# A change to a kernel

A Trainium2 kernel in raw Bass. Each change is traced through the code before it is run; then its result is given, and at the end why.

## The inputs

From the reference program:

~~~python
kernel_name = 'mk_xattn_ffn_d2_seqx_r4_8c0225'
~~~

The reference program's inputs, by name, type and shape:

~~~text
x: float32 [8, 256, 512]
ctx_512: float32 [8, 256, 128]
L0_xattn_Wq: float32 [512, 512]
L0_xattn_Wkv_expand: float32 [1024, 128]
L0_xattn_Wout: float32 [512, 512]
L0_ffn_W1: float32 [2048, 512]
L0_ffn_W2: float32 [512, 2048]
L1_xattn_Wq: float32 [2048, 512]
L1_xattn_w_kc_q: float32 [16, 128, 384]
L1_xattn_w_kc_kv: float32 [16, 128, 128]
L1_xattn_W_qr: float32 [16, 384, 64]
L1_xattn_W_kr: float32 [16, 128, 64]
L1_xattn_Wo: float32 [512, 2048]
L1_ffn_router_w: float32 [8, 512]
L1_ffn_down_w: float32 [8, 16, 512]
L1_ffn_up_w: float32 [8, 512, 16]
~~~

## The kernel

This version passes the check below. Parts that the changes do not touch are left out, as marked.

~~~python
from contextlib import ExitStack
import concourse.bass as bass
from concourse import mybir
F32 = mybir.dt.float32
F32R = mybir.dt.float32r
BF16 = mybir.dt.bfloat16
U32 = mybir.dt.uint32
ALU = mybir.AluOpType
ACT = mybir.ActivationFunctionType
AX = mybir.AxisListType
P = 128
B, S, D = 8, 256, 512
# ... lines 13 to 19 left out
GROUPS = H0 // 4
# ... lines 21 to 23 left out
H1, R1 = 16, 64
PAIRS = H1 // 2
E, EI = 8, 16
G = E * EI
def products(pe, out, pairs, start=True, stop=True):
    last = None
    for n, (lh, ll, rh, rl) in enumerate(pairs):
        pe.matmul(out, ll, rh, start=start and n == 0, stop=False)
        pe.matmul(out, lh, rl, start=False, stop=False)
        last = pe.matmul(out, lh, rh, start=False, stop=stop and n == len(pairs) - 1)
    return last
def f32(ap):
    return ap.bitcast(F32)
# ... lines 37 to 44 left out
    def sb(self, name, shape, dt=F32):
        return self.stack.enter_context(self.nc.sbuf_tensor(f"{self.phase}_{name}", shape, dt))
    def ps(self, name, shape, dt=F32):
        return self.stack.enter_context(self.nc.psum_tensor(f"{self.phase}_{name}", shape, dt))
    def sem(self, name):
        return self.stack.enter_context(self.nc.semaphore(f"{self.phase}_{name}"))
# ... lines 51 to 59 left out
def tile_stats(dve, x_tile, stats, mean_var):
    dve.bn_stats(stats, x_tile)
    dve.drain()
    return dve.bn_aggr(mean_var, stats)
def inverse_deviations(nc, phase, mv, rstd, loads=()):
    with Memory(nc, phase) as m:
# ... lines 66 to 69 left out
        with m.block() as block:
# ... lines 71 to 75 left out
            def _(dve):
# ... lines 77 to 79 left out
                dve.drain()
                dve.tensor_tensor(sq[:, :], rstd[:, :], rstd[:, :], ALU.mult)
                dve.drain()
                dve.tensor_tensor(sq[:, :], sq[:, :], var[:, :], ALU.mult)
                dve.drain()
                dve.tensor_scalar(sq[:, :], sq[:, :], -0.5, 1.5, ALU.mult, ALU.add)
                dve.drain()
# ... lines 87 to 126 left out
def layer0_attention(nc, io, X, mv, rstd, ident, identb, store, w1_raw, w1_in):
    with Memory(nc, "a") as m:
# ... lines 129 to 132 left out
        with Memory(nc, "aw") as w:
# ... lines 134 to 141 left out
            with w.block() as block:
# ... lines 143 to 155 left out
                def _(act):
# ... lines 157 to 160 left out
                    for i, hi in enumerate((wq_h, wkv_h, wo_h)):
                        act.wait_ge(w_in[i], DMA)
                        act.activation(hi[:], raws[i], ACT.Copy).then_inc(split_hi, 1)
                @block.vector
                def _(dve):
                    los = ((wq_h, wq_l), (wkv_h, wkv_l), (wo_h, wo_l))
                    for g in range(TILES // XG):
# ... lines 168 to 170 left out
                        if g < len(los):
                            hi, lo = los[g]
                            dve.wait_ge(split_hi, g + 1)
                            dve.tensor_tensor(lo[:], raws[g], f32(hi[:]), ALU.subtract)
                    dve.drain()
# ... lines 176 to 182 left out
        qk_h, qk_l = m.sb("qk_h", [P, 2, GROUPS, S], F32R), m.sb("qk_l", [P, 2, GROUPS, S], F32R)
# ... lines 184 to 199 left out
        scored, maxed, exped, normed = m.sem("scored"), m.sem("maxed"), m.sem("exped"), m.sem("normed")
# ... lines 201 to 222 left out
        with m.block() as block:
            @block.sync
            def _(sp):
# ... lines 226 to 229 left out
                def stack(b, n_proj3, is_begin=False):
                    sp.wait_ge(work_free, n_proj3 + 1)
                    for j in range(4):
                        if not is_begin:
                            sp.wait_ge(scored, (b * 4 + j) * 2 + 2)
                        src = slice(32 * j, 32 * j + 32)
                        for r, (q, k) in enumerate(((qk_h, qk_h), (qk_l, qk_h), (qk_h, qk_l))):
                            dst = slice(32 * r, 32 * r + 32)
# ... lines 238 to 250 left out
            def _(pe):
                def scores(b, i):
# ... lines 253 to 259 left out
                    last.then_inc(scored, 1)
# ... lines 261 to 265 left out
                    last.then_inc(scored, 1)
# ... lines 267 to 281 left out
                def piece(step, n, bank, slot, nb, ready):
# ... lines 283 to 290 left out
                    elif kind == "proj":
# ... lines 292 to 294 left out
                        cols = slice(i * P, (i + 1) * P)
                        products(pe, out[:, 0:S], [(wq_h[:, c, cols], wq_l[:, c, cols], yT_h[:, c, :], yT_l[:, c, :])
                                                   for c in range(DC)])
                        last = products(pe, out[:, S:2 * S], [(wkv_h[:, cols], wkv_l[:, cols], cT_h[:, :], cT_l[:, :])])
                    elif kind == "v":
                        tok = slice(i * P, (i + 1) * P)
                        last = products(pe, out[:, :], [(cT_h[:, tok], cT_l[:, tok], wkv_h[:, D:2 * D], wkv_l[:, D:2 * D])])
                    elif kind == "pv":
# ... lines 303 to 305 left out
                        for h in range(4):
                            head = slice((4 * h + i) * HD0, (4 * h + i + 1) * HD0)
                            rows = slice(32 * h, 32 * h + 32)
                            pe.matmul(out[rows, 0:S], V[:, 0, head], pT[:, h, 0:S], start=True, stop=False,
                                      tile_position=(0, 32 * h))
                        pe.wait_ge(evac_dve, slot + 1)
                        for h in range(4):
                            head = slice((4 * h + i) * HD0, (4 * h + i + 1) * HD0)
                            rows = slice(32 * h, 32 * h + 32)
                            last = pe.matmul(out[rows, P:S], V[:, 1, head], pT[:, h, S:S + P], start=False, stop=True,
                                             tile_position=(0, 32 * h))
                    elif kind == "out":
                        if i == 0:
                            pe.wait_ge(work_free, ready)
                        tok = slice(i * P, (i + 1) * P)
                        last = products(pe, out[:, :], [(c_h[:, j, tok], c_l[:, j, tok], wo_h[:, j, :], wo_l[:, j, :])
# ... lines 322 to 351 left out
            def _(act):
                act.dma_start(w1_raw, io["w1"].rearrange("(c p) n -> p c n", p=P)).then_inc(w1_in, DMA)
                def split_context(nb, n_v1):
# ... lines 355 to 357 left out
                    act.activation(cT_h[:, :], ctx_raw[:, :], ACT.Copy).then_inc(ctx_hi, 1)
# ... lines 359 to 370 left out
                def copy_probs(slot):
                    act.wait_ge(turned, 2 * slot + 1)
                    act.activation(pT[:, :, 0:S], t_k0[:, :, :], ACT.Copy).then_inc(evac_act, 1)
                def split(step, n, bank, nb):
                    kind, i, out = kind_of(step), int(step.strip("'")[-1]), work[bank]
                    act.wait_ge(worked, n + 1)
                    if kind == "lnt":
                        hi = act.activation(yT_h[:, :, i * P:(i + 1) * P], out[:, :].rearrange("p (c t) -> p c t", c=DC),
                                            ACT.Copy)
                    elif kind == "proj":
# ... lines 381 to 383 left out
                        hi = act.activation(qk_h[:, :, i, :], out[:, :].rearrange("p (a t) -> p a t", a=2), ACT.Copy)
                    else:
                        hi = act.activation(c_h[:, i, :], out[:, 0:S], ACT.Copy)
                    hi.then_inc(work_hi, 1)
                def move_values(nb):
                    act.wait_ge(v_ready, 2 * (nb + 1))
                    act.activation(V[:], next_V[:], ACT.Copy).then_inc(v_moved, 1)
# ... lines 391 to 430 left out
            def _(dve):
                def normalise_y(nb):
                    for t in range(TPB):
                        tile = nb * TPB + t
                        dve.tensor_scalar(y[:, t, :], X[:, bass.ds(tile, 1), :].rearrange("p a d -> p (a d)"),
                                          mv[:, bass.ds(tile, 1), 0:1].rearrange("p a d -> p (a d)"),
                                          rstd[:, bass.ds(tile, 1)], ALU.subtract, ALU.mult).then_inc(y_ready, 1)
                def split_context(nb):
                    dve.wait_ge(ctx_hi, nb + 1)
                    dve.tensor_tensor(cT_l[:, :], ctx_raw[:, :], f32(cT_h[:, :]), ALU.subtract).then_inc(ctx_split, 1)
                def maxima(slot):
                    for part, src in enumerate((s_q0, s_q1)):
                        cols = neg_max[:, 4 * part:4 * part + 4]
                        dve.wait_ge(scored, 2 * slot + part + 1)
                        dve.tensor_reduce(cols, src[:, :, :], AX.X, ALU.max, negate=True)
                        dve.drain()
# ... lines 447 to 452 left out
                def normalise(slot, i):
                    dve.wait_ge(exped, 2 * slot + 2)
                    dve.reciprocal(inv1[:, :], sums[:, 4:8])
                    dve.drain()
# ... lines 457 to 463 left out
                def piece(step, n, n_hi, bank, nb):
                    kind, i, out = kind_of(step), int(step.strip("'")[-1]), work[bank]
                    if kind in SPLIT0:
# ... lines 467 to 470 left out
                        elif kind == "proj":
                            hi, lo = qk_h[:, :, i, :], qk_l[:, :, i, :]
# ... lines 473 to 475 left out
                        dve.tensor_tensor(lo, src, f32(hi), ALU.subtract).then_inc(work_free, 1)
                        return
                    dve.wait_ge(worked, n + 1)
                    if kind == "v":
# ... lines 480 to 482 left out
                        dve.drain().then_inc(v_ready, 1)
# ... lines 484 to 487 left out
                def new_stats(nb):
# ... lines 489 to 491 left out
                    dve.drain()
                    for i in range(TPB):
                        dve.bn_aggr(new_mv[:, i, :], stats[:, i, :])
                    dve.drain()
# ... lines 496 to 525 left out
                def end(at):
# ... lines 527 to 529 left out
                    dve.drain()
# ... lines 531 to 533 left out
def quantise_weights(nc, w1_raw, w2_raw, w1, w2, mean, w1_in, w2_in):
    with Memory(nc, "bw") as w:
# ... lines 536 to 542 left out
        with w.block() as block:
# ... lines 544 to 558 left out
            def _(dve):
                def sums(i):
# ... lines 561 to 563 left out
                    dve.drain()
# ... lines 565 to 568 left out
                    dve.drain()
                    dve.reciprocal(scale[:, i:i + 1], mean[:, i:i + 1])
                    dve.drain()
                for i in range(2):
                    sums(i)
                    for c in range(CH):
                        dve.tensor_scalar(raw[i][:, c, :], raw[i][:, c, :], scale[:, i:i + 1], 1.0, ALU.mult, ALU.min)
                        dve.drain()
                        dve.tensor_scalar(raw[i][:, c, :], raw[i][:, c, :], -1.0, MAGIC, ALU.max, ALU.add).then_inc(rounded, 1)
            @block.scalar
            def _(act):
                for i in range(2):
# ... lines 581 to 584 left out
                    for c in range(CH):
                        act.wait_ge(rounded, i * CH + c + 1)
                        act.activation(dst[i][:, c, :], raw[i][:, c, :], ACT.Copy, bias=-MAGIC)
def layer0_feed_forward(nc, io, X, mv, rstd, ident, identb, store, w1_raw, w1_in, ahead, ahead_in):
    with Memory(nc, "b") as m:
# ... lines 590 to 628 left out
        with m.block() as block:
# ... lines 630 to 672 left out
            def _(act):
                def step(t, par, at):
                    if has(at, 0):
                        for i in range(2):
                            act.wait_ge(h_turned, 2 * t + i + 1)
                            act.activation(hqT[:, i * HALF:(i + 1) * HALF, :], hT[:, i * HALF:(i + 1) * HALF, :], ACT.Copy
                                           ).then_inc(h_copied, 1)
                    if has(at, 1):
                        act.wait_ge(h_scaled, t + 2)
                        after(act, h_quant, t + 1)
                        act.activation(hr[:, :], h[1 - par][:, :], ACT.Copy, scale=q_scale[:, 1:2], bias=MAGIC
                                       ).then_inc(h_rounded, 1)
                    if has(at, 2):
                        for n in range(2):
                            act.wait_ge(upped, 2 * t + n + 5)
                            cols = slice(n * F // 2, (n + 1) * F // 2)
                            act.activation(h[par][:, cols], up[:, cols], ACT.Silu, scale=s1[:, par:par + 1]
                                           ).then_inc(silued, 1)
                    if has(at, 3):
                        act.wait_ge(x_turned, t + 4)
                        act.activation(xqT[:], xT[:], ACT.Copy).then_inc(x_copied, 1)
                all_steps(act, step)
            @block.vector
            def _(dve):
                def scales(i):
                    dve.drain()
                    dve.tensor_scalar(unit[:, i:i + 1], amax[:, i:i + 1], 1e-5, 1.0 / 127.0, ALU.max, ALU.mult)
                    dve.drain()
# ... lines 701 to 711 left out
                def quantise_tokens(t, par):
                    after(dve, x_turned, t - 1)
                    dve.tensor_scalar(y[:, :], X[:, bass.ds(t, 1), :].rearrange("p a d -> p (a d)"),
                                      mv[:, bass.ds(t, 1), 0:1].rearrange("p a d -> p (a d)"),
                                      rstd[:, bass.ds(t, 1)], ALU.subtract, ALU.mult)
                    dve.drain()
# ... lines 718 to 720 left out
                    dve.drain()
                    dve.tensor_scalar(yr[:, :], y[:, :], q_scale[:, 0:1], MAGIC, ALU.mult, ALU.add)
                    dve.drain()
# ... lines 724 to 728 left out
                def new_stats(t):
                    xt = X[:, bass.ds(t, 1), :].rearrange("p a d -> p (a d)")
                    tile_stats(dve, xt, stats[:, :], new_mv[:, :])
                    dve.drain()
                    dve.tensor_copy(mv[:, bass.ds(t, 1), :].rearrange("p a d -> p (a d)"), new_mv[:, :])
                def step(t, par, at):
# ... lines 735 to 742 left out
                    else:
                        dve.drain()
# ... lines 745 to 748 left out
                dve.drain()
                new_stats(TILES - 1)
def score_weights(nc, io, A_h, A_l, ahead, ahead_in, ident, loads):
    with Memory(nc, "cw") as w:
        wq, kcq, wqr, _ = ahead
        midT = w.sb("midT", [P, PAIRS, P])
        mid = w.sb("mid", [P, H1, R1])
        AT = w.sb("AT", [P, PAIRS, D])
# ... lines 757 to 762 left out
        with w.block() as block:
# ... lines 764 to 771 left out
            def _(pe):
                pe.wait_ge(ahead_in, 4 * DMA)
                for p in range(PAIRS):
                    out = banks[p // PB][:, p % PB * P:(p % PB + 1) * P]
                    for c in range(3):
                        for i in range(2):
                            last = pe.matmul(out[i * R1:(i + 1) * R1, :], wqr[:, 2 * p + i, c, :], kcq[:, 2 * p + i, c, :],
                                             start=c == 0, stop=c == 2, tile_position=(0, i * R1))
# ... lines 780 to 786 left out
                for p in range(PAIRS):
# ... lines 788 to 790 left out
                    for i in range(2):
                        last = pe.matmul(banks[2 + p % 2][i * R1:(i + 1) * R1, :], mid[:, 2 * p + i, :], wq[:, 2 * p + i, :],
                                         start=True, stop=True, tile_position=(0, i * R1))
# ... lines 794 to 804 left out
            def _(act):
                for g in range(2):
                    act.wait_ge(midT_made, g + 1)
                    act.activation(midT[:, g * PB:(g + 1) * PB, :], banks[g][:, :].rearrange("p (h r) -> p h r", h=PB),
                                   ACT.Copy).then_inc(midT_moved, 1)
                for g in range(2):
                    act.wait_ge(mid_made, g + 1)
                    act.activation(mid[:, 2 * g * PB:2 * (g + 1) * PB, :], turned[g][:, :].rearrange("p (h r) -> p h r", r=R1),
                                   ACT.Copy).then_inc(mid_moved, 1)
                for p in range(PAIRS):
                    act.wait_ge(AT_made, p + 1)
                    act.activation(AT[:, p, :], banks[2 + p % 2][:, :], ACT.Copy).then_inc(AT_moved, 1)
                for n in range(2 * DC):
                    act.wait_ge(A_made, n + 1)
                    act.activation(A_h[:, n % DC, n // DC * D:(n // DC + 1) * D], turned[2 + n % 2][:, :], ACT.Copy
                                   ).then_inc(A_hi, 1)
            @block.vector
            def _(dve):
                for n in range(2 * DC):
                    cols = slice(n // DC * D, (n // DC + 1) * D)
                    dve.wait_ge(A_hi, n + 1)
                    dve.tensor_tensor(A_l[:, n % DC, cols], turned[2 + n % 2][:, :], f32(A_h[:, n % DC, cols]),
                                      ALU.subtract).then_inc(A_lo, 1)
def value_weights(nc, io, kr_h, kr_l, VO_h, VO_l, kckv, wo, wo_in, rope_first):
    with Memory(nc, "cv") as w:
        kr = w.sb("kr", [P, H1 * R1])
        banks = [w.ps(f"bank{i}", [P, D]) for i in range(4)]
        kr_in, made, split_hi, split_lo, kr_hi = (
            w.sem("kr_in"), w.sem("made"), w.sem("split_hi"), w.sem("split_lo"), w.sem("kr_hi"))
        with w.block() as block:
            @block.sync
            def _(sp):
                sp.dma_start(kr[:], io["kr"]).then_inc(kr_in, DMA)
            @block.gpsimd
            def _(pool):
                rope_first(pool)
            @block.tensor
            def _(pe):
                pe.wait_ge(wo_in, DMA)
                for h in range(H1):
                    if h >= 4:
                        pe.wait_ge(split_lo, h - 3)
                    pe.matmul(banks[h % 4][:, :], kckv[:, h, :], wo[:, h, :], start=True, stop=True).then_inc(made, 1)
            @block.scalar
            def _(act):
                act.wait_ge(kr_in, DMA)
                act.activation(kr_h[:, :], kr[:, :], ACT.Copy).then_inc(kr_hi, 1)
                for h in range(H1):
                    act.wait_ge(made, h + 1)
                    act.activation(VO_h[:, h, :], banks[h % 4][:, :], ACT.Copy).then_inc(split_hi, 1)
            @block.vector
            def _(dve):
                dve.wait_ge(kr_hi, 1)
                dve.tensor_tensor(kr_l[:, :], kr[:, :], f32(kr_h[:, :]), ALU.subtract)
                for h in range(H1):
                    dve.wait_ge(split_hi, h + 1)
                    dve.tensor_tensor(VO_l[:, h, :], banks[h % 4][:, :], f32(VO_h[:, h, :]), ALU.subtract
                                      ).then_inc(split_lo, 1)
def layer1_attention(nc, io, X, mv, rstd, ident, store, ahead, ahead_in, expert_raw, expert_in):
    with Memory(nc, "c") as m:
        A_h, A_l = (store.place(name, at, [P, DC, H1 * R1], F32R) for name, at in (("A_h", 18), ("A_l", 22)))
        VO_h, VO_l = (store.place(name, at, [P, H1, D], F32R) for name, at in (("VO_h", 0), ("VO_l", 8)))
        wo, wo_in = store.place("wo1", 8, [P, H1, D]), m.sem("wo_in")
        kr_h, kr_l = m.sb("kr_h", [P, H1 * R1], F32R), m.sb("kr_l", [P, H1 * R1], F32R)
        table = m.sb("table", [P, 4, S])
        ctx_raw = m.sb("ctx_raw", [P, 4, S])
        ctx_sum = m.sb("ctx_sum", [P, 2, S])
        kv_h = [m.sb(f"kv_h{i}", [P, 2, S], F32R) for i in range(2)]
        kv_l = [m.sb(f"kv_l{i}", [P, 2, S], F32R) for i in range(2)]
        table_in, ctx_in, kv_ready = m.sem("table_in"), m.sem("ctx_in"), m.sem("kv_ready")
        def make_rope(pool, b, par):
            pool.wait_ge(ctx_in, (b + 1) * DMA)
            pool.tensor_tensor(ctx_raw[:], ctx_raw[:], table[:], ALU.mult)
            pool.drain()
            pool.tensor_tensor(ctx_sum[:], ctx_raw[:, 0:2, :], ctx_raw[:, 2:4, :], ALU.add)
            pool.drain()
            pool.tensor_copy(kv_h[par][:], ctx_sum[:])
            pool.drain()
            pool.tensor_tensor(kv_l[par][:], ctx_sum[:], f32(kv_h[par][:]), ALU.subtract).then_inc(kv_ready, 1)
        def rope_first(pool):
            pool.wait_ge(table_in, DMA)
            make_rope(pool, 0, 0)
        first_context = io["ctx1"][0:1, :, :, :].rearrange("b p a s -> p (b a) s")
        score_weights(nc, io, A_h, A_l, ahead, ahead_in, ident,
                      (((table[:], io["table"], table_in), (ctx_raw[:], first_context, ctx_in)),
                       ((wo, io["wo1"].rearrange("(h k) n -> k h n", k=P), wo_in),)))
        value_weights(nc, io, kr_h, kr_l, VO_h, VO_l, ahead[3], wo, wo_in, rope_first)
# ... lines 892 to 898 stand in the diff
        c_h, c_l = (store.place(name, at, [P, 2 * S], F32R) for name, at in (("c1_h", 26), ("c1_l", 27)))
        stats, new_mv = m.sb("stats", [P, TPB, 6]), m.sb("new_mv", [P, TPB, 2])
        score = [m.ps(f"score{i}", [P, 2, S]) for i in range(2)]
        turn = [m.ps(f"turn{i}", [P, 2 * S]) for i in range(2)]
# ... lines 903 to 909 stand in the diff
        outed, added = m.sem("outed"), m.sem("added")
        LASTP = PAIRS - 1
        def a_no(b, slot, what):
            if slot == -1:
                return ("lnt", "proj").index(what)
            return b * 9 + 2 + slot + (1 if slot == LASTP and what == "proj" else 0)
        def b_no(b, slot, what, last=False):
            if slot == -1:
                return 0
            return b * 9 + slot + (1 if slot == LASTP and what == "pv" and not last else 0)
        def first(n):
            return isinstance(n, int) and n <= 0
        def all_slots(slots):
            def run(eng):
                slots(0, 0, True, False)
                with eng.Fori(0, (B - 2) // 2) as r:
                    slots(2 * r + 1, 1, False, False)
                    slots(2 * r + 2, 0, False, False)
                slots(B - 1, (B - 1) % 2, False, True)
            return run
        with m.block() as block:
            @block.sync
            def _(sp):
                for dst, name in zip(expert_raw, ("wd", "wu", "iota")):
                    src = io[name].rearrange("(c p) n -> p c n", p=P) if name == "wd" else io[name]
                    sp.dma_start(dst[:], src).then_inc(expert_in, DMA)
                with sp.Fori(1, B) as b:
                    sp.wait_ge(kv_ready, b)
                    sp.dma_start(ctx_raw[:], io["ctx1"][bass.ds(b, 1), :, :, :].rearrange("b p a s -> p (b a) s")
                                 ).then_inc(ctx_in, DMA)
            @block.gpsimd
            def _(pool):
                def rope(b, par):
                    if not isinstance(b, int) or b >= 2:
                        pool.wait_ge(b_made, b_no(b - 1, 0, "pv") + 1)
                    make_rope(pool, b, par)
                rope(1, 1)
                with pool.Fori(1, B // 2) as r:
                    rope(2 * r, 0)
                    rope(2 * r + 1, 1)
            @block.tensor
            def _(pe):
                def transpose_y(b, t):
                    bank, free, n, made = ((bank_a, a_free, None, a_made), (bank_b, b_free, None, b_made))[t]
                    pe.wait_ge(y_ready, b * TPB + t + 1)
                    for c in range(DC):
                        last = pe.transpose(bank[:, c * P:(c + 1) * P], y[:, t, c * P:(c + 1) * P], ident[:, :])
                    last.then_inc(made, 1)
                def project(b, par, p, n):
                    pe.wait_ge(a_free, n)
                    cols = slice(p * P, (p + 1) * P)
                    products(pe, bank_a[:, 0:S], [(A_h[:, c, cols], A_l[:, c, cols], yT_h[:, c, :], yT_l[:, c, :])
                                                  for c in range(DC)])
                    products(pe, bank_a[:, S:2 * S], [(kr_h[:, cols], kr_l[:, cols], kv_h[par][:, 1, :], kv_l[par][:, 1, :])]
# ... lines 964 to 977 stand in the diff
                        if not first(s):
                            pe.wait_ge(turn_lo, 2 * s - 1 + k)
                        for hq in range(4):
                            last = pe.transpose(turn[k][:, hq * P:(hq + 1) * P], probs[p % 2][:, hq, k * P:(k + 1) * P], ident[:, :])
                        last.then_inc(turned, 1)
                def attend(s, par, n):
                    pe.wait_ge(b_free, n)
                    for k in range(2):
                        pe.wait_ge(turn_lo, 2 * s + k + 1)
                        kv = slice(k * P, (k + 1) * P)
                        pe.matmul(bank_b[:, :], kv_l[par][:, 0, kv], pT_h[:, k, :], start=k == 0, stop=False)
                        pe.matmul(bank_b[:, :], kv_h[par][:, 0, kv], pT_l[:, k, :], start=False, stop=False)
                        last = pe.matmul(bank_b[:, :], kv_h[par][:, 0, kv], pT_h[:, k, :], start=False, stop=k == 1)
                    last.then_inc(b_made, 1)
                def project_out(b, p, n_pv):
                    pe.wait_ge(b_free, n_pv + 1)
                    if p == 0 and not first(b):
                        pe.wait_ge(added, b * TPB)
                    for t in range(TPB):
                        last = products(pe, acc[t][:, :], [(c_h[:, h * S + t * P:h * S + (t + 1) * P],
                                                            c_l[:, h * S + t * P:h * S + (t + 1) * P],
                                                            VO_h[:, 2 * p + h, :], VO_l[:, 2 * p + h, :]) for h in range(2)],
                                        start=p == 0, stop=p == LASTP)
                        if p == LASTP:
                            last.then_inc(outed, 1)
                def slots(b, par, is_first, is_last):
                    for p in range(PAIRS):
                        s = b * PAIRS + p
                        n_proj = a_no(b, p - 1, "proj") if p > 0 else (1 if is_first else a_no(b - 1, LASTP, "proj"))
                        scores(b, p, n_proj)
                        if p == LASTP and not is_last:
                            pe.wait_ge(a_free, a_no(b, p, "lnt"))
                            transpose_y(b + 1, 0)
                            pe.wait_ge(b_free, b_no(b, p, "lnt"))
                            transpose_y(b + 1, 1)
                        if p > 0 or not is_first:
                            transpose_probs(s - 1, (p - 1) % 2)
                        if p < LASTP:
                            project(b, par, p + 1, a_no(b, p, "proj"))
                        if p >= 2:
                            project_out(b, p - 2, b_no(b, p - 1, "pv"))
                        elif not is_first:
                            project_out(b - 1, PAIRS - 2 + p, b_no(b - 1, LASTP, "pv") if p == 0 else b_no(b, 0, "pv"))
                        if p == LASTP and not is_last:
                            pe.wait_ge(b_free, b_no(b, p, "lnt") + 1)
                            pe.wait_ge(kv_ready, b + 2)
                            project(b + 1, 1 - par, 0, a_no(b, p, "proj"))
                        if p > 0 or not is_first:
                            attend(s - 1, par if p > 0 else 1 - par, b_no(b, p, "pv", is_last))
                transpose_y(0, 0)
                transpose_y(0, 1)
                pe.wait_ge(b_free, 1)
                pe.wait_ge(kv_ready, 1)
                project(0, 0, 0, 1)
                all_slots(slots)(pe)
                end = B - 1
                transpose_probs(B * PAIRS - 1, LASTP % 2)
                project_out(end, LASTP - 1, b_no(end, LASTP, "pv", True))
                attend(B * PAIRS - 1, end % 2, b_no(end, LASTP, "pv", True) + 1)
                project_out(end, LASTP, b_no(end, LASTP, "pv", True) + 1)
            @block.scalar
            def _(act):
                def split_y(t, n):
                    bank, made, hi = ((bank_a, a_made, a_hi), (bank_b, b_made, b_hi))[t]
                    act.wait_ge(made, n + 1)
                    act.activation(yT_h[:, :, t * P:(t + 1) * P], bank[:, :].rearrange("p (c t) -> p c t", c=DC), ACT.Copy
# ... lines 1044 to 1050 stand in the diff
                def split_probs(s):
                    for k in range(2):
                        act.wait_ge(turned, 2 * s + k + 1)
                        act.activation(pT_h[:, k, :], turn[k][:, :], ACT.Copy).then_inc(turn_hi, 1)
                def exponentials(s, p):
                    if not isinstance(s, int) or s >= 2:
                        act.wait_ge(turned, 2 * s - 2)
                    for h in range(2):
                        act.wait_ge(maxed, 2 * s + h + 1)
                        for t in range(TPB):
                            i = 2 * h + t
                            last = act.activation(probs[p % 2][:, i, :], score[h][:, t, :], ACT.Exp, bias=neg_max[:, i:i + 1],
                                                  accum_out=sums[:, i:i + 1])
                    last.then_inc(exped, 1)
                def slots(b, par, is_first, is_last):
                    for p in range(PAIRS):
                        s = b * PAIRS + p
                        if p == LASTP and not is_last:
                            split_y(0, a_no(b, p, "lnt"))
                            split_y(1, b_no(b, p, "lnt"))
                        if p > 0 or not is_first:
                            split_probs(s - 1)
                        exponentials(s, p)
                        if p < LASTP or not is_last:
                            split_proj(a_no(b, p, "proj"))
                        if p > 0 or not is_first:
                            split_context(b_no(b, p, "pv", is_last))
                split_y(0, 0)
                split_y(1, 0)
                split_proj(1)
                all_slots(slots)(act)
                split_probs(B * PAIRS - 1)
                split_context(b_no(B - 1, LASTP, "pv", True) + 1)
            @block.vector
            def _(dve):
                def normalise_y(b):
                    for t in range(TPB):
                        tile = b * TPB + t
                        dve.tensor_scalar(y[:, t, :], X[:, bass.ds(tile, 1), :].rearrange("p a d -> p (a d)"),
                                          mv[:, bass.ds(tile, 1), 0:1].rearrange("p a d -> p (a d)"),
                                          rstd[:, bass.ds(tile, 1)], ALU.subtract, ALU.mult).then_inc(y_ready, 1)
                def split_y(t, n):
                    bank, hi, free = ((bank_a, a_hi, a_free), (bank_b, b_hi, b_free))[t]
                    dve.wait_ge(hi, n + 1)
                    cols = slice(t * P, (t + 1) * P)
                    dve.tensor_tensor(yT_l[:, :, cols], bank[:, :].rearrange("p (c t) -> p c t", c=DC), f32(yT_h[:, :, cols]),
# ... lines 1097 to 1103 stand in the diff
                def split_probs(s):
                    for k in range(2):
                        dve.wait_ge(turn_hi, 2 * s + k + 1)
                        dve.tensor_tensor(pT_l[:, k, :], turn[k][:, :], f32(pT_h[:, k, :]), ALU.subtract).then_inc(turn_lo, 1)
                def maxima(s):
                    for h in range(2):
                        dve.wait_ge(scored, 4 * s + 2 * h + 2)
                        dve.tensor_reduce(neg_max[:, 2 * h:2 * h + 2], score[h][:, :, :], AX.X, ALU.max, negate=True
                                          ).then_inc(maxed, 1)
                def normalise(s, p):
                    dve.wait_ge(exped, s + 1)
                    dve.reciprocal(inv[:, :], sums[:, :])
                    dve.drain()
                    for i in range(4):
                        last = dve.tensor_scalar(probs[p % 2][:, i, :], probs[p % 2][:, i, :], inv[:, i:i + 1], None, ALU.mult)
                    last.then_inc(normed, 1)
                def add_output(b):
                    for t in range(TPB):
                        tile = b * TPB + t
                        xt = X[:, bass.ds(tile, 1), :].rearrange("p a d -> p (a d)")
                        dve.wait_ge(outed, b * TPB + t + 1)
                        dve.tensor_tensor(xt, xt, acc[t][:, :], ALU.add).then_inc(added, 1)
                        dve.drain()
                        tile_stats(dve, xt, stats[:, t, :], new_mv[:, t, :])
                        dve.drain()
                        dve.tensor_copy(mv[:, bass.ds(tile, 1), :].rearrange("p a d -> p (a d)"), new_mv[:, t, :])
                def slots(b, par, is_first, is_last):
                    for p in range(PAIRS):
                        s = b * PAIRS + p
                        maxima(s)
                        if p == LASTP and not is_last:
                            split_y(0, a_no(b, p, "lnt"))
                            split_y(1, b_no(b, p, "lnt"))
                        if p > 0 or not is_first:
                            split_probs(s - 1)
                        normalise(s, p)
                        if p < LASTP or not is_last:
                            split_proj(a_no(b, p, "proj"))
                        if p == LASTP - 1 and not is_last:
                            normalise_y(b + 1)
                        if p > 0 or not is_first:
                            split_context(b_no(b, p, "pv", is_last))
                        if p == 1 and not is_first:
                            add_output(b - 1)
                normalise_y(0)
                split_y(0, 0)
                split_y(1, 0)
                split_proj(1)
                all_slots(slots)(dve)
                split_probs(B * PAIRS - 1)
                split_context(b_no(B - 1, LASTP, "pv", True) + 1)
                add_output(B - 1)
def layer1_experts(nc, io, out_dram, X, mv, rstd, ident, expert_raw, expert_in):
    GE = G + E
    with Memory(nc, "d") as m:
        wd, wu, iota = expert_raw
        wd_h, wd_l = m.sb("wd_h", [P, DC, GE], F32R), m.sb("wd_l", [P, DC, GE], F32R)
        wu_h, wu_l = m.sb("wu_h", [P, D], F32R), m.sb("wu_l", [P, D], F32R)
        inverse_deviations(nc, "ds", mv, rstd)
        y = m.sb("y", [P, TPB, D])
        yT_h, yT_l = m.sb("yT_h", [P, TPB, DC, P], F32R), m.sb("yT_l", [P, TPB, DC, P], F32R)
        neg_max, sums = m.sb("neg_max", [P, TPB]), m.sb("sums", [P, TPB])
        weight, top, index = m.sb("weight", [P, TPB, E]), m.sb("top", [P, TPB, 8]), m.sb("index", [P, TPB, 8], U32)
        index_f, mask, gate = m.sb("index_f", [P, TPB, 8]), m.sb("mask", [P, TPB, E]), m.sb("gate", [P, TPB, E])
        act_h = m.sb("act_h", [P, TPB, G])
        g_h, g_l = m.sb("g_h", [P, TPB * P], F32R), m.sb("g_l", [P, TPB * P], F32R)
        turn = m.ps("turn", [P, TPB, DC, P])
        hidden = [m.ps(f"hidden{i}", [P, TPB, S]) for i in range(2)]
        turn_g = m.ps("turn_g", [P, 4 * P])
        up = m.ps("up", [P, TPB, D])
        y_ready, turned, y_hi, y_lo = m.sem("y_ready"), m.sem("turned"), m.sem("y_hi"), m.sem("y_lo")
        hid, acted, maxed, exped = m.sem("hid"), m.sem("acted"), m.sem("maxed"), m.sem("exped")
        g_ready, g_turned, g_hi, g_lo = m.sem("g_ready"), m.sem("g_turned"), m.sem("g_hi"), m.sem("g_lo")
        upped, added, stored = m.sem("upped"), m.sem("added"), m.sem("stored")
        w_hi, w_lo = m.sem("w_hi"), m.sem("w_lo")
        def after(eng, sem, n):
            if not isinstance(n, int) or n > 0:
                eng.wait_ge(sem, n)
        def all_steps(eng, step):
            for b in range(-3, 1):
# ... lines 1184 to 1191 left out
        with m.block() as block:
# ... lines 1193 to 1200 left out
            def _(pe):
                def step(b, par, at):
                    if has(at, 1):
# ... lines 1204 to 1207 left out
                        for t in range(TPB):
                            last = products(pe, hidden[1 - par][:, t, 0:GE], [(yT_h[:, t, c, :], yT_l[:, t, c, :], wd_h[:, c, :], wd_l[:, c, :])
# ... lines 1210 to 1217 left out
                    if has(at, -1):
                        pe.wait_ge(g_lo, b)
                        after(pe, added, (b - 1) * TPB)
                        for t in range(TPB):
                            tok = slice(t * P, (t + 1) * P)
                            last = products(pe, up[:, t, :], [(g_h[:, tok], g_l[:, tok], wu_h[:, :], wu_l[:, :])])
# ... lines 1224 to 1232 left out
            def _(act):
                def step(b, par, at):
                    if has(at, 2):
                        act.wait_ge(turned, b + 3)
                        act.activation(yT_h[:], turn[:], ACT.Copy).then_inc(y_hi, 1)
                    if has(at, 0):
                        act.wait_ge(g_turned, b + 1)
                        act.activation(g_h[:, :], turn_g[:, 0:TPB * P], ACT.Copy).then_inc(g_hi, 1)
                    if has(at, 1):
# ... lines 1242 to 1245 left out
                        act.drain().then_inc(exped, 1)
                        act.activation(act_h[:], hidden[1 - par][:, :, 0:G], ACT.Silu).then_inc(acted, 1)
                act.wait_ge(expert_in, 3 * DMA)
                act.activation(wd_h[:], wd[:], ACT.Copy).then_inc(w_hi, 1)
                act.activation(wu_h[:], wu[:], ACT.Copy).then_inc(w_hi, 1)
                all_steps(act, step)
            @block.vector
            def _(dve):
                def normalise_y(b):
                    after(dve, turned, b)
                    for t in range(TPB):
                        tile = b * TPB + t
                        last = dve.tensor_scalar(y[:, t, :], X[:, bass.ds(tile, 1), :].rearrange("p a d -> p (a d)"),
                                                 mv[:, bass.ds(tile, 1), 0:1].rearrange("p a d -> p (a d)"),
                                                 rstd[:, bass.ds(tile, 1)], ALU.subtract, ALU.mult)
                    last.then_inc(y_ready, 1)
                def gates(b):
                    dve.wait_ge(exped, b + 1)
                    dve.reciprocal(sums[:, :], sums[:, :])
                    dve.drain()
                    for t in range(TPB):
                        dve.tensor_scalar(weight[:, t, :], weight[:, t, :], sums[:, t:t + 1], None, ALU.mult)
                    dve.drain()
                    for t in range(TPB):
                        dve.max(top[:, t, :], weight[:, t, :])
                    dve.drain()
                    for t in range(TPB):
                        dve.max_index(index[:, t, :], top[:, t, :], weight[:, t, :])
                    dve.drain()
                    dve.tensor_copy(index_f[:], index[:])
                    dve.drain()
                    for t in range(TPB):
                        dve.tensor_scalar(mask[:, t, :], iota[:, :], index_f[:, t, 0:1], None, ALU.is_equal)
                    dve.drain()
# ... lines 1280 to 1282 left out
                    dve.drain()
                    dve.tensor_tensor(gate[:], mask[:], weight[:], ALU.mult)
                    dve.drain()
# ... lines 1286 to 1289 left out
                def split_weights():
                    for n, (lo, raw, hi) in enumerate(((wd_l, wd, wd_h), (wu_l, wu, wu_h))):
                        dve.wait_ge(w_hi, n + 1)
                        dve.tensor_tensor(lo[:], raw[:], f32(hi[:]), ALU.subtract).then_inc(w_lo, 1)
                def step(b, par, at):
# ... lines 1295 to 1299 left out
                    if has(at, 2):
                        dve.wait_ge(y_hi, b + 3)
                        dve.tensor_tensor(yT_l[:], turn[:], f32(yT_h[:]), ALU.subtract).then_inc(y_lo, 1)
                    if has(at, 0):
                        dve.wait_ge(g_hi, b + 1)
                        dve.tensor_tensor(g_l[:, :], turn_g[:, 0:TPB * P], f32(g_h[:, :]), ALU.subtract).then_inc(g_lo, 1)
# ... lines 1306 to 1315 left out
def program(nc, io, out, until=9):
    with Memory(nc, "g") as g:
# ... lines 1318 to 1324 left out
        ahead = (store.place("wq1", 0, [P, H1, D]), store.place("kcq", 8, [P, H1, 3, P]),
                 store.place("wqr", 14, [P, H1, 3, R1]), store.place("kckv", 26, [P, H1, CTX]))
# ... lines 1327 to 1344 left out
def arrays(x, ctx_512, L0_xattn_Wq, L0_xattn_Wkv_expand, L0_xattn_Wout, L0_ffn_W1, L0_ffn_W2, L1_xattn_Wq, L1_xattn_w_kc_q,
# ... lines 1346 to 1360 left out
    return {
# ... lines 1362 to 1375 left out
        "kr": c(np.asarray(L1_xattn_W_kr).transpose(1, 0, 2).reshape(CTX, H1 * R1)),
# ... lines 1377 to 1394 left out
~~~

## The check

Each version is built for the chip and then run in the instruction-level simulator with its race detector on. The run must end, and the outputs must be finite and agree with the reference within bounds. A version can fail by a data race, a semaphore race, a deadlock, NaN or inf, wrong values, a read of memory that it has not written, or a refusal by the build. The simulator fills memory that was never written with NaN and refuses most reads of bytes that still belong to an earlier tile.

## Change 1, to the kernel above

~~~diff
--- before.py
+++ after.py
@@ -892,7 +892,9 @@
         inverse_deviations(nc, "cs", mv, rstd)
         y = m.sb("y", [P, TPB, D])
         yT_h, yT_l = m.sb("yT_h", [P, DC, S], F32R), m.sb("yT_l", [P, DC, S], F32R)
-        qk_h, qk_l = m.sb("qk_h", [P, 2 * S], F32R), m.sb("qk_l", [P, 2 * S], F32R)
+        qk = [m.sb(f"qk{i}", [P, 2 * S], F32R) for i in range(2)]
+        k_lo = m.sb("k_lo", [P, S], F32R)
+        own, other = (slice(0, R1), slice(R1, P)), (slice(R1, P), slice(0, R1))
         neg_max, sums, inv = m.sb("neg_max", [P, 4]), m.sb("sums", [P, 4]), m.sb("inv", [P, 4])
         probs = [store.place(f"probs1_{i}", 16 + i, [P, 4, S]) for i in range(2)]
         pT_h, pT_l = m.sb("pT_h", [P, 2, 2 * S], F32R), m.sb("pT_l", [P, 2, 2 * S], F32R)
@@ -903,7 +905,7 @@
         bank_a, bank_b = m.ps("bank_a", [P, D]), m.ps("bank_b", [P, D])
         acc = [m.ps(f"acc{i}", [P, D]) for i in range(TPB)]
         y_ready = m.sem("y_ready")
-        a_made, a_hi, a_free = m.sem("a_made"), m.sem("a_hi"), m.sem("a_free")
+        a_made, a_hi, a_free, a_copied = m.sem("a_made"), m.sem("a_hi"), m.sem("a_free"), m.sem("a_copied")
         b_made, b_hi, b_free = m.sem("b_made"), m.sem("b_hi"), m.sem("b_free")
         scored, maxed, exped, normed = m.sem("scored"), m.sem("maxed"), m.sem("exped"), m.sem("normed")
         turned, turn_hi, turn_lo = m.sem("turned"), m.sem("turn_hi"), m.sem("turn_lo")
@@ -964,14 +966,15 @@
                              ).then_inc(a_made, 1)
                 def scores(b, p, n_proj):
                     pe.wait_ge(a_free, n_proj + 1)
+                    pe.wait_ge(a_copied, b * PAIRS + p + 1)
                     if not first(b * PAIRS + p):
                         pe.wait_ge(exped, b * PAIRS + p)
                     for h in range(2):
-                        rows = slice(h * R1, (h + 1) * R1)
                         for t in range(TPB):
                             q = slice(t * P, (t + 1) * P)
-                            products(pe, score[h][:, t, :], [(qk_h[rows, q], qk_l[rows, q], qk_h[rows, S:2 * S], qk_l[rows, S:2 * S])]
-                                     ).then_inc(scored, 1)
+                            pe.matmul(score[h][:, t, :], qk[h][:, q], qk[h][:, S:2 * S], start=True, stop=False)
+                            pe.matmul(score[h][:, t, :], qk[h][own[h], q], k_lo[own[h], :], start=False, stop=True
+                                      ).then_inc(scored, 1)
                 def transpose_probs(s, p):
                     pe.wait_ge(normed, s + 1)
                     for k in range(2):
@@ -1044,7 +1047,12 @@
                                    ).then_inc(hi, 1)
                 def split_proj(n):
                     act.wait_ge(a_made, n + 1)
-                    act.activation(qk_h[:, :], bank_a[:, :], ACT.Copy).then_inc(a_hi, 1)
+                    for h in range(2):
+                        last = act.activation(qk[h][own[h], :], bank_a[own[h], :], ACT.Copy)
+                    last.then_inc(a_hi, 1)
+                    for h in range(2):
+                        last = act.activation(qk[h][other[h], S:2 * S], bank_a[own[h], S:2 * S], ACT.Copy)
+                    last.then_inc(a_copied, 1)
                 def split_context(n):
                     act.wait_ge(b_made, n + 1)
                     act.activation(c_h[:, :], bank_b[:, :], ACT.Copy).then_inc(b_hi, 1)
@@ -1097,7 +1105,12 @@
                                       ALU.subtract).then_inc(free, 1)
                 def split_proj(n):
                     dve.wait_ge(a_hi, n + 1)
-                    dve.tensor_tensor(qk_l[:, :], bank_a[:, :], f32(qk_h[:, :]), ALU.subtract).then_inc(a_free, 1)
+                    for h in range(2):
+                        dve.tensor_tensor(qk[h][other[h], 0:S], bank_a[own[h], 0:S], f32(qk[h][own[h], 0:S]), ALU.subtract)
+                    for h in range(2):
+                        last = dve.tensor_tensor(k_lo[own[h], :], bank_a[own[h], S:2 * S], f32(qk[h][own[h], S:2 * S]),
+                                                 ALU.subtract)
+                    last.then_inc(a_free, 1)
                 def split_context(n):
                     dve.wait_ge(b_hi, n + 1)
                     dve.tensor_tensor(c_l[:, :], bank_b[:, :], f32(c_h[:, :]), ALU.subtract).then_inc(b_free, 1)
~~~

### Trace

1. The hunks, in order.
- Allocation: `qk_h, qk_l` become `qk[0]`, `qk[1]` ([128, 512] F32R each) and `k_lo` ([128, 256] F32R). `own` = (0:64, 64:128), `other` = (64:128, 0:64).
- Semaphores: `a_copied` is added.
- PE `scores`: a new wait on `a_copied`; three 64-row products become one 128-row matmul and one 64-row matmul into `score[h][:, t, :]`.
- ACT `split_proj`: two copies of `bank_a[own[h], :]`, then `a_hi`; two more reads of `bank_a[own[h], S:2 * S]` into `qk[h][other[h], S:2 * S]`, then `a_copied`.
- DVE `split_proj`: four subtractions that read `bank_a` and write `qk[h][other[h], 0:S]` and `k_lo`, then `a_free`.

2. Space and first writes. SBUF grows by `k_lo`, 256 × 4 = 1024 bytes per partition; the total cannot be formed from the printed lines. PSUM allocation is unchanged. For `qk[h]`: own rows, columns 0:512, come from ACT's first pair; other rows, 0:256, from DVE; other rows, 256:512, from ACT's second pair. `k_lo[own[0]]` and `k_lo[own[1]]` together cover 128 partitions. Every byte that `scores` reads has a writer in `split_proj`.

3. Arithmetic. `project` puts the query part in `bank_a[:, 0:S]` and the key part in `bank_a[:, S:2 * S]`, head h on rows `own[h]`. For head h the stationary `qk[h][:, q]` holds q_hi on own rows and q_lo on other rows. The moving `qk[h][:, S:2 * S]` holds k_hi on both halves. The first matmul gives q_hi·k_hi + q_lo·k_hi. The second, `qk[h][own[h], q]` against `k_lo[own[h], :]`, adds q_hi·k_lo. These are the three terms of `products`, so the values would agree if the ordering held.

4. Accumulation flags. `score[h]` is [128, 2, 256] fp32, 2 KiB, one bank. For t = 0 the pair runs `start=True`, then `start=False, stop=True`; t = 1 then starts anew. The start at t = 1 clears the bits of the bank, but the t = 0 group is finished and its data stays. `scored` still rises four times per slot, which fits `dve.wait_ge(scored, 4 * s + 2 * h + 2)`.

5. Operand legality. Each DVE subtraction has one PSUM input and one SBUF input, so no instruction has two SBUF inputs in different quadrants. Outputs shift from partition 0 to 64 or back, at quadrant starts. The second matmul has both operands on the same rows `own[h]`, starting at 0 or 64. A 128-row matmul followed by a 64-row matmul into one bank is new: the Trainium skill's page "PSUM — Partial Sum Buffer" reports collisions for different row tiles of one tiling mode and does not say what a mixed pair does. This point and the partition shift on ACT stay open as a lesser chance of a build refusal.

6. The count of `a_copied`. ACT calls `split_proj(1)` before the slots, giving 1; `scores(0, 0)` waits for 0·8 + 0 + 1 = 1. In slot s, `split_proj` runs `if p < LASTP or not is_last`, raising the count to s + 2, and slot s + 1 waits for s + 2. Middle trip b = 3, p = 7: s = 31 leaves 33, and slot 32 waits for 33. Last: slot 63 waits for 64; increments number 1 + 63 = 64. One engine increments it, in queue order, so each wait has a single meaning and can be met.

7. Is `bank_a` read by two engines at once? In the passing code ACT reads the bank once with `.then_inc(a_hi, 1)`, and DVE reads only after `dve.wait_ge(a_hi, n + 1)`: the two readers take turns. After the change `last.then_inc(a_hi, 1)` sits on the second of four copies. First call, n = 1: `split_y(0, 0)` has made `a_hi` 1, and the first pair of copies makes it 2. DVE's `wait_ge(a_hi, 2)` passes at that moment.

8. What each engine does next. ACT goes on with `act.activation(qk[h][other[h], S:2 * S], bank_a[own[h], S:2 * S], ACT.Copy)` for h = 0 (partitions 0:64) and h = 1 (64:128). DVE starts with `bank_a[own[0], 0:S]` (partitions 0:64), then `bank_a[own[1], 0:S]`, then columns 256:512 of both halves. `bank_a` is [128, 512] fp32, one 2 KiB bank. So ACT's third copy and DVE's first subtraction both address quadrants 0 and 1 of the same bank, and the later ones share quadrants 2 and 3.

9. Does any line order them? DVE's `split_proj` has the one wait, on `a_hi`. `a_copied` is waited on only by `pe.wait_ge(a_copied, b * PAIRS + p + 1)`. ACT's second pair has no wait on `a_free`. On the first call DVE's earlier waits are `a_hi` ≥ 1 and `b_hi` ≥ 1 from `split_y`, both raised before ACT's `split_proj`. Nothing therefore links ACT's third and fourth reads with DVE's four reads, in either direction.

10. Does read against read count? The Trainium skill's page "PSUM — Partial Sum Buffer" states that any two of TensorE, ScalarE and VectorE on one bank and quadrant at once collide, ScalarE read with VectorE read included, and disjoint columns included. The pair in step 8 is that case. It is unordered on every schedule, first at `split_proj(1)` and again in each of the 63 later calls.

11. Can PE overwrite `bank_a` while ACT's second pair still reads it? `project` waits only on `a_free`, which no longer implies that ACT is done. Program order on PE puts `scores` first: after `split_proj(1)` comes `scores(0, 0)` with its `a_copied` ≥ 1 wait, then `project(0, 0, 1, …)`. At p = 7, `transpose_y(b + 1, 0)` follows `scores(b, 7)`, which waited for the copies of slot 8b + 6. That wait closes the write-after-read.

12. Can `qk` or `k_lo` be rewritten while `scores` reads them? ACT waits `a_made` ≥ n + 1, raised by the last matmul of `project`, issued after `scores` of the same slot. The Trainium skill's page "TensorE: Matmul & The Clock Gate" states that matmuls start and finish in program order, so the score reads are done. DVE follows through `a_hi`. SBUF writes by ACT (other rows, 256:512) and DVE (other rows, 0:256) are disjoint, and DVE reads only own rows, covered by `a_hi`.

13. Weighing. Counts, first writes and arithmetic close, and no deadlock cycle appears. The fault that holds on every schedule is the unordered ACT and DVE access to the bank `bank_a` in steps 8 to 10, met at the first `split_proj`. A build refusal from step 5 would come earlier but rests on nothing printed. The forecast is a PSUM bank conflict reported as a data race; a pass would need the detector to ignore two readers of one bank.

Verdict before the run: it fails with a data race (chance of passing: 17 in 100).

### Result

The version failed with a data race.

~~~text
PsumBankConflict: PSUM bank conflict (core 0): DVE READ(c_bank_a) and the earlier Activation READ(c_bank_a) both use PSUM bank 4, partitions 0-31, and nothing orders them: the earlier instruction is Activation instruction #545 and engine DVE is only synchronized with Activation instructions through #544.
Prior Instruction I-6358 : ACT Activation out=[dt.float32r@c_qk0_set+33024:[[512, 64], [1, 256]]] in=[dt.float32@c_bank_a_set+256:[[512, 64], [1, 256]], 0, 1, 0] func=ActivationFunctionType.Copy 
Current Instruction I-7187 : DVE TensorTensor wait:S[c_a_hi]>=2 out=[dt.float32r@c_qk0_set+32768:[[512, 64], [1, 256]]] in=[dt.float32@c_bank_a_set:[[512, 64], [1, 256]], dt.float32@c_qk0_set:[[512, 64], [1, 256]]] op=AluOpType.subtract 
~~~

## Trying a fix

Steps 7 to 10 hold: Activation #545 is the third copy, reading `c_bank_a` for `c_qk0_set+33024`; `c_a_hi` >= 2 reaches only #544, the second. `a_hi` must follow all four copies; `a_free` then covers them for PE, so `a_copied` is redundant.

~~~diff
--- before.py
+++ after.py
@@ -906,5 +906,5 @@
         acc = [m.ps(f"acc{i}", [P, D]) for i in range(TPB)]
         y_ready = m.sem("y_ready")
-        a_made, a_hi, a_free, a_copied = m.sem("a_made"), m.sem("a_hi"), m.sem("a_free"), m.sem("a_copied")
+        a_made, a_hi, a_free = m.sem("a_made"), m.sem("a_hi"), m.sem("a_free")
         b_made, b_hi, b_free = m.sem("b_made"), m.sem("b_hi"), m.sem("b_free")
         scored, maxed, exped, normed = m.sem("scored"), m.sem("maxed"), m.sem("exped"), m.sem("normed")
@@ -967,5 +967,4 @@
                 def scores(b, p, n_proj):
                     pe.wait_ge(a_free, n_proj + 1)
-                    pe.wait_ge(a_copied, b * PAIRS + p + 1)
                     if not first(b * PAIRS + p):
                         pe.wait_ge(exped, b * PAIRS + p)
@@ -1049,9 +1048,8 @@
                     act.wait_ge(a_made, n + 1)
                     for h in range(2):
-                        last = act.activation(qk[h][own[h], :], bank_a[own[h], :], ACT.Copy)
-                    last.then_inc(a_hi, 1)
+                        act.activation(qk[h][own[h], :], bank_a[own[h], :], ACT.Copy)
                     for h in range(2):
                         last = act.activation(qk[h][other[h], S:2 * S], bank_a[own[h], S:2 * S], ACT.Copy)
-                    last.then_inc(a_copied, 1)
+                    last.then_inc(a_hi, 1)
                 def split_context(n):
                     act.wait_ge(b_made, n + 1)
~~~

DVE now starts after the fourth copy, so the two readers of `bank_a` take turns. `a_hi` still rises once per call, and no count moves. PE's `a_free` wait covers ACT through DVE, as in the passing kernel, for both `qk` and the overwrite of `bank_a`. The remaining risk is a second fault hidden so far: the 128-row and 64-row matmuls that share a score bank, or the partition shifts. The build already accepted these, so a pass is likely. Chance of passing: 87 in 100.

The patched version passed the check.

The run confirms that one `a_hi` increment after the fourth copy orders the two readers of `bank_a`; the version was not run on a chip. The patch cures the fault. It gives up `a_copied` and the overlap of ACT's second pair with DVE's subtractions, and keeps the split operands and the shorter score products. Dropping `a_copied` was not tested alone.

## Why change 1 failed

Two engines may not use one PSUM bank and quadrant at once, reads and disjoint columns included; the Trainium skill's page "PSUM — Partial Sum Buffer" states it. Before the change, `a_hi` sat on ACT's only read of the bank in `split_proj`. A chip's results would be harmed wherever the reads overlap in time: by that page they raise `PSUM_COLLISION` and mostly get wrong data (this kernel not run on a chip).

The trace in hindsight. Steps 7 to 10 decided it; step 8 named the reported pair.

Two clauses are false. Step 8, "the later ones share quadrants 2 and 3": DVE's third read, `bank_a[own[0], S:2 * S]`, lies in quadrants 0 and 1. Step 5, "Outputs shift from partition 0 to 64 or back": two of the four subtractions shift, while the `k_lo[own[h], :]` writes keep their partitions.

The counts of step 6 hold for the failing version (1, 33, 64); the patched version has no `a_copied`. The doubt of step 5 about a refusal is settled: the version built, and the patched version keeps the mixed 128-row and 64-row matmuls and the shifted ACT copies. Their behaviour on a chip was not tested. No second fault was named, and no deciding step rested on left-out lines.

To carry over. When a change adds ScalarE reads of a PSUM bank after the increment that releases VectorE onto that bank, check that some wait still orders those reads against each VectorE access to the same bank and quadrant, in one direction or the other. Reads by two engines of one bank and quadrant at the same time collide even on disjoint columns.
